# Deformable convolution, self-attention and routed expert feed-forward in one block

A Trainium2 kernel in raw Bass, and a series of changes to it. Each change is traced through the code, then its result is given.

The kernel processes eight chunks of four image rows. ScalarE copies the offsets out of PSUM and forms hat weights, VectorE builds a 7 × 7 stencil and multiplies shifted rows by it into a ring of seven `prod` buffers, and TensorE sums the products in `bank[3]`. Points that reach too far are handled on GpSimd (Pool): for each such point four gathers fill `got`, which is weighted and added into `fix`, and `collect` adds `fix` to the sampled sum. Attention, expert routing and a feed-forward with layer norms follow. The engines are ordered by explicit semaphores; Pool's own instructions count on `pool` through the `Own` helper, whose `base + n` must match the increments really made, branches not taken included.

## The inputs

The reference program's inputs, by name, type and shape:

~~~text
x: float32 [4, 32, 32, 128]
L0_conv_in_w: float32 [128, 128]
L0_conv_in_b: float32 [128]
L0_conv_out_w: float32 [128, 128]
L0_conv_out_b: float32 [128]
L0_conv_off_w: float32 [128, 144]
L0_conv_off_b: float32 [144]
L0_conv_mask_w: float32 [128, 72]
L0_conv_mask_b: float32 [72]
L0_conv_dw_k: float32 [128, 1, 3, 3]
L0_conv_bn_g: float32 [128]
L0_conv_bn_b: float32 [128]
L0_conv_bn_m: float32 [128]
L0_conv_bn_v: float32 [128]
L1_attn_W: float32 [128, 128]
L1_ffn_Wr: float32 [128, 8]
L1_ffn_br: float32 [8]
L1_ffn_W1: float32 [8, 128, 256]
L1_ffn_b1: float32 [8, 256]
L1_ffn_W2: float32 [8, 256, 128]
L1_ffn_b2: float32 [8, 128]
L1_ffn_gamma: float32 [128]
L1_ffn_beta: float32 [128]
~~~

## The kernel

This version passes the check below. Parts that the changes do not touch are left out, as marked.

~~~python
from contextlib import ExitStack
import concourse.bass as bass
from concourse import mybir
ALU = mybir.AluOpType
ACT = mybir.ActivationFunctionType
AX = mybir.AxisListType
F32 = mybir.dt.float32
I32 = mybir.dt.int32
U32 = mybir.dt.uint32
B, H, W, C = 4, 32, 32, 128
P = 128
G, PTS = 8, 9
CG = C // G
GP = G * PTS
REACH = 2
TAPS = 2 * REACH + 1
WIN = TAPS + 2
PAD = WIN // 2
HP, WP = H + 2 * PAD, W + 2 * PAD
ROWS = 4
CHUNKS = H // ROWS
CT = ROWS * P
TOK = H * W
TILES = TOK // P
HALF = CHUNKS // 2
SLOTS = ROWS * (HALF - 1) + ROWS + WIN - 1
STENCIL = WIN * WIN
PROD = 7
E = 8
FF = 256
FH = FF // P
CAPACITY = -(-B * TOK * 5 // (4 * E))
GN_EPS = BN_EPS = LN_EPS = 1e-5
GN_C = 4
SEGS = [0, 10, 20, 30, 40, STENCIL]
BIG_SHIFT = 4.0
class Own:
    def __init__(self, eng, sem):
        self.eng, self.sem, self.base, self.n, self.alone = eng, sem, 0, 0, None
    def __call__(self, ins):
        ins.then_inc(self.sem, 1)
        self.n += 1
        return ins
    def wait(self):
        self.eng.wait_ge(self.sem, self.base + self.n)
        if self.alone is not None:
            self.eng.sem_inc(self.alone, 1)
    def link(self, ins):
        self(ins)
        self.wait()
    def enter(self, i, per, at=None):
        self.saved = self.n if at is None else at
        self.base, self.n, self.per = i * per + self.saved, 0, per
    def leave(self, turns):
        assert self.n == self.per, (self.n, self.per)
        self.base, self.n = 0, self.saved + turns * self.per
def hybrid_block_kernel(nc, x, in_w, in_b, out_w, out_b, off_w, off_b, mask_w, mask_b, dw_k, bn_g, bn_b,
                        bn_m, bn_v, attn_w, wr, br, w1, b1, w2, b2, gamma, beta, out):
    padded = nc.dram_tensor("padded", (B, WP, HP, C), F32, kind="Internal").ap()
    with ExitStack() as ctx:
        def sb(name, shape, dt=F32):
            return ctx.enter_context(nc.sbuf_tensor(name, shape, dt))
        def sem(name):
            return ctx.enter_context(nc.semaphore(name))
        bank = [ctx.enter_context(nc.psum_tensor(f"bank{i}", [P, 512], F32)) for i in range(4)]
        pair = [ctx.enter_context(nc.psum_tensor(f"pair{i}", [P, 1024], F32)) for i in range(2)]
# ... lines 67 to 140 left out
        def reuse(n):
            at[0] += n
            assert at[0] <= WIN * SLOTS * C
            return over_shifted[:, at[0] - n:at[0]]
# ... lines 145 to 170 left out
        def flat_rows(q):
            return over_prod[:, q, :] if q < PROD else samp[:, :]
# ... lines 173 to 261 left out
        N_W = 19
        x_tiles = x.rearrange("n (k r) w c -> n (r w) k c", r=ROWS)
        out_tiles = out.rearrange("n (k r) w c -> n (r w) k c", r=ROWS)
        PIECE = 2 * ROWS
        PCS = H // PIECE
        N_PADS = B * (2 * PAD + 2)
        FIRST = ROWS + WIN - 1
        PIECES = [(0, FIRST)] + [(FIRST + ROWS * k, FIRST + ROWS * (k + 1)) for k in range(HALF - 1)]
        block = ctx.enter_context(nc.Block())
        @block.sync
        def _(sp):
# ... lines 273 to 289 left out
            def copies(i, r0, r1, s0):
                for d in range(WIN):
                    sp.dma_start(shifted[:, d, s0 * G:(s0 + r1 - r0) * G, :]
                                 .rearrange("p s c -> p (s c)"),
                                 padded[:, d:d + W, r0:r1, :].rearrange("n w y c -> n w (y c)")
                                 ).then_inc(copies_in, 16)
                sp.wait_ge(copies_in, 16 * WIN * (i + 1))
# ... lines 297 to 322 left out
            for q in range(2 * B):
                sp.wait_ge(res3_done, q + 1)
                sp.dma_start(out_tiles[q // 2][:, 4 * (q % 2):4 * (q % 2) + 4, :],
                             res[:, 4 * q:4 * q + 4, :]).then_inc(stored, 16)
            sp.wait_ge(stored, 16 * 2 * B)
        @block.scalar
        def _(sc):
# ... lines 330 to 335 left out
                     (br_sb[:, :], br.rearrange("(a n) -> a n", a=1))]
            for i, v in enumerate((in_b, out_b, gamma, beta)):
                loads.append((bias_rows[:, i, :], v.rearrange("(a n) -> a n", a=1)))
            for i, v in enumerate((bn_g, bn_b, bn_m, bn_v)):
                loads.append((bn_sb[:, i:i + 1], v.rearrange("(n a) -> n a", a=1)))
            for dst, src in loads:
                sc.dma_start(dst, src, allow_slow_non_contiguous=True).then_inc(w_in, 16)
            assert len(loads) == N_W
            for i in range(2 * B):
                sc.wait_ge(gn_in, i + 1)
                if i == 0:
                    sc.wait_ge(zeros_set, 2)
                n, h = i // 2, i % 2
                sc.activation(xg[:, 1 + 16 * h:17 + 16 * h, n, 1:W + 1],
                              bank[i % 4][:, :].rearrange("c (y w) -> c y w", w=W),
                              ACT.Copy).then_inc(xt_copied, 1)
            sc.wait_ge(xg_ready, B)
            for q in range(CHUNKS):
                sc.activation(flat_rows(q).rearrange("c (y n w) -> c y n w", y=ROWS, n=B),
                              xg[:, 1 + ROWS * q:1 + ROWS * (q + 1), :, 1:W + 1], ACT.Copy).then_inc(flat_done, 1)
            def prepare(k):
# ... lines 357 to 363 left out
                sc.activation(off[:, :, :], pair[0][:, :].rearrange("p (r o) -> p r o", r=ROWS)[:, :, 0:3 * GP],
                              ACT.Copy).then_inc(off_done, 1)
                sc.wait_ge(off_done, k + 1)
                sc.wait_ge(hats_used, k + 1)
                for t in range(TAPS):
# ... lines 369 to 371 left out
                        ACT.Abs, bias=tap_bias[:, t:t + 1]))
                own.wait()
                hf = hats[:, :, :, :].rearrange("p a g t -> p (a g t)")
                sc.activation(hf, hf, ACT.Relu, bias=tap_bias[:, TAPS:TAPS + 1], scale=-1.0).then_inc(hats_done, 1)
                sc.wait_ge(logits_done, k + 1)
                mf = mask[:, :, :].rearrange("p g q -> p (g q)")
                sc.activation(mf, mf, ACT.Exp).then_inc(exp_done, 1)
            def copy_out(k):
                sc.wait_ge(samp_tp, k + 1)
                sc.wait_ge(conv_out, k)
                sc.activation(samp_t[:, :, :, :].rearrange("c n r w -> c r n w"),
                              bank[2][:, :].rearrange("c (r n w) -> c r n w", r=ROWS, n=B),
                              ACT.Copy).then_inc(samp_t_done, 1)
            sc.wait_ge(fold_done, 1)
            sc.wait_ge(consts, 1)
            prepare(0)
            with sc.Fori(0, CHUNKS - 1) as k:
                own.enter(k, TAPS)
                prepare(k + 1)
# ... lines 391 to 393 left out
            def copy_t(i, done, out_sem, sums):
                sc.wait_ge(done, i + 1)
                n, h = i // 2, i % 2
                kw = {"accum_out": tok_sum[:, i:i + 1]} if sums else {}
                sc.activation(normed_t[:, n, h * 512:(h + 1) * 512], bank[i % 2][:, :], ACT.Copy, **kw
                              ).then_inc(out_sem, 1)
# ... lines 400 to 405 left out
            def exps(i, s):
                sc.wait_ge(max_done, i + 1)
                sc.activation(probs[:, s, :], pair[s][:, :], ACT.Exp, bias=neg_max[:, s:s + 1],
                              accum_out=den[:, s:s + 1]).then_inc(prob_done, 1)
            def half_probs(i):
                sc.wait_ge(probs_tp, 2 * i + 1)
                sc.activation(probs_t[:, 0:512], bank[0][:, :], ACT.Copy).then_inc(probs_t_a, 1)
# ... lines 413 to 435 left out
        def _(pe):
            pe.wait_ge(consts, 1)
            for i in range(2 * B):
                if i % 2 == 0:
                    pe.wait_ge(x_in[i // 2], 16)
                if i >= 4:
                    pe.wait_ge(xt_copied, i - 3)
                    pe.wait_ge(gn_in, i - 3)
                for t in range(4):
                    mm = pe.transpose(bank[i % 4][:, t * P:(t + 1) * P], res[:, 4 * i + t, :], ident[:, :])
                mm.then_inc(xt_done, 1)
            pe.wait_ge(w_in, 16 * N_W)
            pe.matmul(pair[0][:, 0:4 * C], ones[0:1, :], bias_rows[:, :, :].rearrange("a v c -> a (v c)"),
                      start=True, stop=True).then_inc(bias_mm, 1)
            pe.wait_ge(gn_in, 2 * B + 1)
            pe.matmul(pair[1][:, 0:B], group_mean[:, :], gn_mv[:, :, 0], start=True, stop=True).then_inc(gn_mm, 1)
            pe.wait_ge(gn_in, 2 * B + 2)
            pe.matmul(pair[1][:, 512:512 + B], group_mean[:, :], gn_v[:, 1, :], start=True, stop=True
                      ).then_inc(gn_mm, 1)
            for q in range(CHUNKS):
                pe.wait_ge(flat_done, q + 1)
                if q >= 2:
                    pe.wait_ge(proj_out, q - 1)
                for r in range(ROWS):
                    mm = pe.matmul(bank[q % 2][:, r * P:(r + 1) * P], flat_rows(q)[:, r * P:(r + 1) * P],
                                   in_w_sb[:, :], start=True, stop=True)
                mm.then_inc(proj_mm, 1)
            pe.sem_inc(prod_free, PROD)
            def offsets(k):
                pe.wait_ge(x1_done, k + 1)
                pe.wait_ge(fold_done, 1)
                pe.wait_ge(off_done, k)
                for r in range(ROWS):
                    o = pair[0][:, r * 256:r * 256 + 3 * GP]
                    pe.matmul(o, x1[:, r * P:(r + 1) * P], offmask_w[:, :], start=True, stop=False)
                    mm = pe.matmul(o, ones[0:1, :], offmask_b[:, :], start=False, stop=True)
                mm.then_inc(off_mm, 1)
            def count_far(k):
                pe.wait_ge(masks_done, k + 1)
                pe.wait_ge(far_done, k)
                pe.matmul(pair[1][:, 0:ROWS * GP], ones[:, :], far[:, :], start=True, stop=True).then_inc(far_mm, 1)
            def add_up(k, s):
                for d in range(SEGS[s], SEGS[s + 1]):
                    pe.wait_ge(prod_done, k * STENCIL + d + 1)
                    pe.matmul(bank[3][:, :], ident[:, :], prod[:, d % PROD, :, :].rearrange("p g c -> p (g c)"),
                              start=(d == 0), stop=(d == STENCIL - 1)).then_inc(prod_free, 1)
            def project(k):
                pe.wait_ge(samp_done, k + 1)
                for r in range(ROWS):
                    mm = pe.transpose(bank[2][:, r * P:(r + 1) * P], samp[:, r * P:(r + 1) * P], ident[:, :])
                mm.then_inc(samp_tp, 1)
                pe.wait_ge(samp_t_done, k + 1)
                pe.wait_ge(res1_done, k)
                for n in range(B):
                    mm = pe.matmul(bank[0][:, n * P:(n + 1) * P], samp_t[:, n, :, :].rearrange("c r w -> c (r w)"),
                                   out_w_sb[:, :], start=True, stop=True)
                mm.then_inc(conv_out, 1)
            pe.wait_ge(proj_out, CHUNKS)
            offsets(0)
            count_far(0)
            with pe.Fori(0, CHUNKS - 1) as k:
                add_up(k, 0)
# ... lines 498 to 507 left out
            def transposes(i, normed_sem, tp_sem, copied):
                pe.wait_ge(normed_sem, i // 2 + 1)
                if i >= 2:
                    pe.wait_ge(copied, i - 1)
                for t in range(4):
                    mm = pe.transpose(bank[i % 2][:, t * P:(t + 1) * P], normed[:, 4 * i + t, :], ident[:, :])
                mm.then_inc(tp_sem, 1)
# ... lines 515 to 523 left out
            def scores(i):
                n, t = divmod(i, TILES)
                if i == 0:
                    pe.wait_ge(keyed_done, 2 * B)
                if i >= 2:
                    pe.wait_ge(prob_done, i - 1)
                for h in range(2):
                    mm = pe.matmul(pair[i % 2][:, h * 512:(h + 1) * 512], keyed[:, n, t * P:(t + 1) * P],
                                   normed_t[:, n, h * 512:(h + 1) * 512], start=True, stop=True)
                mm.then_inc(score_mm, 1)
# ... lines 534 to 568 left out
            def up(q):
                n = q // 2
                if q % 2 == 0:
                    pe.wait_ge(experts_in[n], 96)
                for f in range(4):
                    i = 4 * q + f
                    if i >= 2:
                        pe.wait_ge(gelu_done, i - 1)
                    pe.matmul(bank[f % 2][:, :], w1_sel[:, 2 * n + f // 2, (f % 2) * P:(f % 2 + 1) * P],
                              normed_t[:, n, (q % 2) * 512:(q % 2 + 1) * 512], start=True, stop=True
                              ).then_inc(up_mm, 1)
# ... lines 580 to 601 left out
        def _(gp):
# ... lines 603 to 608 left out
            own.wait()
            own(gp.affine_select(out=ident[:, :], in_=ident[:, :], compare_op=ALU.not_equal, fill=1.0, base=0,
                                 pattern=[[-1, P]], channel_multiplier=1))
            gm = group_mean[:, :].rearrange("p (g j) -> p g j", j=GN_C)
            own.link(gp.affine_select(out=gm, in_=gm, compare_op=ALU.is_ge, fill=0.0, base=0,
                                      pattern=[[-GN_C, P // GN_C], [0, GN_C]], channel_multiplier=1))
            own.link(gp.affine_select(out=gm, in_=gm, compare_op=ALU.is_ge, fill=0.0, base=GN_C - 1,
                                      pattern=[[GN_C, P // GN_C], [0, GN_C]], channel_multiplier=-1))
            for t in range(TAPS):
                gp.memset(tap_bias[:, t:t + 1], float(REACH - t))
            gp.memset(tap_bias[:, TAPS:TAPS + 1], 1.0)
            own.link(gp.memset(neg_half[:, :], -0.5))
            own.link(gp.iota(rank[:, :], pattern=[[-1, E]], base=E, channel_multiplier=0,
                             allow_small_or_imprecise_dtypes=True))
            for n in range(B):
                own.link(gp.tensor_copy(cols4[:, n, :], ones[0:B, :])) if n == 0 else \
                    own.link(gp.tensor_copy(cols4[:, n, :], ones[0:B, :]))
            gp.affine_select(out=cols4[:, :, :], in_=cols4[:, :, :], compare_op=ALU.is_equal, fill=0.0, base=0,
                             pattern=[[-1, B], [0, P]], channel_multiplier=1).then_inc(consts, 1)
            for n in range(B):
                own.link(gp.iota(grid_i[32 * n:32 * n + 32, 0:GP].rearrange("p (g a b) -> p g a b", g=G, a=3),
                            pattern=[[0, G], [1, 3], [0, 3]], base=-1, channel_multiplier=1))
                own.link(gp.iota(part_i[32 * n:32 * n + 32, :], pattern=[[0, 1]],
                            base=(n * WP + PAD) * HP * G + PAD * G, channel_multiplier=0))
            own.link(gp.iota(grid_i[:, GP:2 * GP].rearrange("p (g a b) -> p g a b", g=G, a=3),
                        pattern=[[0, G], [0, 3], [1, 3]], base=-1, channel_multiplier=0))
            own.link(gp.iota(low_i[:, 0:GP].rearrange("p (g a) -> p g a", g=G),
                        pattern=[[1, G], [0, PTS]], base=0, channel_multiplier=0))
            own.link(gp.tensor_copy(grid[:, :], grid_i[:, :]))
            own.link(gp.tensor_copy(part_f[:, :], part_i[:, :]))
            own.link(gp.tensor_copy(cell0[:, :], low_i[:, 0:GP]))
            own.link(gp.tensor_scalar(cell0[:, :], cell0[:, :], part_f[:, 0:1], None, ALU.add))
            gp.wait_ge(bn_var, 1)
            gp.tensor_tensor(bn_fold[:, 3:4], bn_fold[:, 2:3], neg_half[:, 0:1], ALU.pow).then_inc(bn_rstd, 1)
            gp.wait_ge(gn_var, 1)
            gp.tensor_tensor(gn_v[:, 3, :], gn_v[:, 2, :], neg_half[:, 0:B], ALU.pow).then_inc(gn_rstd, 1)
            def wait(what, count):
                gp.wait_ge(what, count)
                gp.sem_inc(waited, 1)
            own.alone = waited
            gp.sem_inc(fix_done, 1)
            ROW_STEPS, POINT_STEPS = 32, 7
            for q in range(PCS):
                wait(padded_out[q], 16)
            wait(pads_out, 16 * N_PADS)
            start = own.n
            per_row = 1 + ROW_STEPS + GP * POINT_STEPS
            per_chunk = 1 + ROWS * per_row
            table = padded.rearrange("n w y (g c) -> (n w y g) c", g=G)
            with gp.Fori(0, CHUNKS) as k:
                wait(samp_done, k)
                own.base, own.n = k * per_chunk + start, 0
                own(gp.memset(fix[:, :, :], 0.0))
                wait(off_done, k + 1)
                wait(masks_done, k + 1)
                wait(far_done, k + 1)
                with gp.Fori(0, ROWS) as r:
                    row0 = k * per_chunk + (start + 1) + r * per_row
                    any_far = gp.value_load(far_rows[0:1, bass.ds(r, 1)], min_val=0, max_val=P * GP)
                    with gp.If(any_far > 0):
                        own.base, own.n = row0, 0
                        own(gp.tensor_copy(pos[:, :], off[:, bass.ds(r, 1), 0:2 * GP].rearrange("p r o -> p (r o)")))
                        own(gp.tensor_copy(far_m[:, :], mask_far[:, bass.ds(r * GP, GP)]))
                        own.wait()
                        own.link(gp.tensor_tensor(pos[:, :], pos[:, :], grid[:, :], ALU.add))
                        own.link(gp.tensor_scalar(pos[:, :], pos[:, :], 33.0, -2.0, ALU.min, ALU.max))
                        own.link(gp.tensor_copy(low_i[:, :], pos[:, :]))
                        own.link(gp.tensor_copy(low[:, :], low_i[:, :]))
                        own.link(gp.tensor_tensor(over[:, :], low[:, :], pos[:, :], ALU.subtract))
                        own.link(gp.tensor_scalar(over[:, :], over[:, :], 0.0, None, ALU.is_gt))
                        own.link(gp.tensor_tensor(low[:, :], low[:, :], over[:, :], ALU.subtract))
                        own.link(gp.tensor_tensor(frac[:, 1, :], pos[:, :], low[:, :], ALU.subtract))
# ... lines 681 to 690 left out
                        own.wait()
                        own.link(gp.tensor_scalar(inside[:, :, :], inside[:, :, :], 0.0, None, ALU.is_equal))
                        own.link(gp.tensor_tensor(frac[:, :, :], frac[:, :, :], inside[:, :, :], ALU.mult))
                        own(gp.tensor_scalar(corner[:, :, 0:GP], corner[:, :, 0:GP], float(HP * G), 0.0,
                                             ALU.mult, ALU.add))
                        own(gp.tensor_scalar(corner[:, :, GP:], corner[:, :, GP:], float(G), 0.0, ALU.mult, ALU.add))
                        own.wait()
                        for a in range(2):
                            own.link(gp.tensor_tensor(cell_f[:, :], corner[:, a, 0:GP], cell0[:, :], ALU.add))
                            own.link(gp.tensor_tensor(cell_t[:, :], far_m[:, :], frac[:, a, 0:GP], ALU.mult))
                            for b in range(2):
                                own(gp.tensor_tensor(cells[:, :, 2 * a + b], cell_f[:, :], corner[:, b, GP:], ALU.add))
                                own(gp.tensor_tensor(cell_w[:, :, 2 * a + b], cell_t[:, :], frac[:, b, GP:], ALU.mult))
                            own.wait()
                        assert own.n == ROW_STEPS, own.n
                        with gp.Fori(0, G) as g:
                            with gp.Fori(0, PTS) as q:
                                point = g * PTS + q
                                count = gp.value_load(far_count[0:1, bass.ds(r * GP + point, 1)], min_val=0, max_val=P)
                                own.base, own.n = row0 + (ROW_STEPS + point * POINT_STEPS), 0
                                with gp.If(count > 0):
                                    own(gp.tensor_copy(cell_now[:, :], cells[:, bass.ds(point, 1), :]
                                                       .rearrange("p a b -> p (a b)")))
                                    own(gp.tensor_copy(w_now[:, :], cell_w[:, bass.ds(point, 1), :]
                                                       .rearrange("p a b -> p (a b)")))
                                    own.wait()
                                    for a in range(4):
                                        gp.indirect_dma_start(
                                            out=got[:, a, :], out_offset=None, in_=table,
                                            in_offset=bass.IndirectOffsetOnAxis(ap=cell_now[:, a:a + 1], axis=0)
                                        ).then_inc(gathered, 16)
                                    gp.wait_ge(gathered, 64)
                                    gp.inc_swdge_sem([gathered], [64], mode="sub")
                                    own.link(gp.tensor_tensor(got[:, :, :], got[:, :, :],
                                                              w_now[:, :].unsqueeze(2).to_broadcast([P, 4, CG]), ALU.mult))
                                    to = fix[:, bass.ds(r * G + g, 1), :].rearrange("p a c -> p (a c)")
                                    for a in range(4):
                                        own.link(gp.tensor_tensor(to, to, got[:, a, :], ALU.add))
                                    assert own.n == POINT_STEPS
                                with gp.Else():
                                    gp.sem_inc(pool, POINT_STEPS)
                        gp.nop()
                    with gp.Else():
                        gp.sem_inc(pool, per_row - 1)
                    own.base, own.n = row0 + (per_row - 1), 0
                    own.link(gp.tensor_scalar(grid[:, GP:], grid[:, GP:], 1.0, 0.0, ALU.add, ALU.add))
                own.base, own.n = (k + 1) * per_chunk + start, 0
                own.wait()
                gp.sem_inc(fix_done, 1)
            own.base, own.n, own.alone = 0, start + CHUNKS * per_chunk, None
            for done, out_sem in ((var1, rstd1), (var2, rstd2)):
                for n in range(B):
                    gp.wait_ge(done, n + 1)
                    gp.tensor_tensor(rstd[:, n * TILES:(n + 1) * TILES], mv[:, n * TILES:(n + 1) * TILES, 1],
                                     neg_half[:, 0:TILES], ALU.pow).then_inc(out_sem, 1)
            for q in range(2 * B):
                gp.wait_ge(var3, q + 1)
                gp.tensor_tensor(rstd[:, 4 * q:4 * q + 4], mv[:, 4 * q:4 * q + 4, 1], neg_half[:, 0:4], ALU.pow
                                 ).then_inc(rstd3, 1)
        @block.vector
        def _(ve):
            own = Own(ve, dve)
            for i in range(2 * B):
                ve.wait_ge(xt_done, i + 1)
                ve.bn_stats(gn_stats[:, i // 2, i % 2, :], bank[i % 4][:, :]).then_inc(gn_in, 1)
            ve.wait_ge(gn_in, 2 * B)
            for n in range(B):
                last = ve.bn_aggr(gn_mv[:, n, :], gn_stats[:, n, :, :].rearrange("p a b -> p (a b)"))
            last.then_inc(gn_in, 1)
            ve.wait_ge(w_in, 16 * N_W)
            for src, dst in ((off_raw, offmask_w), (off_b_raw, offmask_b)):
                own(ve.tensor_copy(dst[:, 0:2 * GP].rearrange("p (a g) -> p a g", a=2),
                                   src[:, :].rearrange("p (g a) -> p a g", a=2)))
            ve.tensor_scalar(bn_fold[:, 2:3], bn_sb[:, 3:4], BN_EPS, None, ALU.add).then_inc(bn_var, 1)
            ve.wait_ge(bias_mm, 1)
            own(ve.tensor_copy(bias_all[:, :, :].rearrange("p v c -> p (v c)"), pair[0][:, 0:4 * C]))
# ... lines 767 to 769 left out
            own.link(ve.tensor_tensor(gn_v[:, 2, :], gn_v[:, 2, :], gn_v[:, 2, :], ALU.mult))
            ve.tensor_tensor(gn_v[:, 1, :], gn_v[:, 2, :], gn_mv[:, :, 1], ALU.add).then_inc(gn_in, 1)
            ve.wait_ge(gn_mm, 2)
            ve.tensor_scalar(gn_v[:, 2, :], pair[1][:, 512:512 + B], GN_EPS, None, ALU.add).then_inc(gn_var, 1)
            ve.wait_ge(bn_rstd, 1)
            own.link(ve.tensor_tensor(bn_fold[:, 0:1], bn_sb[:, 0:1], bn_fold[:, 3:4], ALU.mult))
            own.link(ve.tensor_tensor(bn_fold[:, 1:2], bn_sb[:, 2:3], bn_fold[:, 0:1], ALU.mult))
            own.link(ve.tensor_tensor(bn_fold[:, 1:2], bn_sb[:, 1:2], bn_fold[:, 1:2], ALU.subtract))
            ve.tensor_scalar(bn_fold[:, 0:2], bn_fold[:, 0:2], 0.5, None, ALU.mult).then_inc(fold_done, 1)
            ve.wait_ge(gn_rstd, 1)
            ve.wait_ge(xt_copied, 2 * B)
# ... lines 781 to 789 left out
            def convolve(k):
                for t in range(9):
                    src = xg_rows[:, bass.ds((k * ROWS + t // 3) * B, ROWS * B), t % 3:t % 3 + W]
                    if t == 0:
                        own.link(ve.tensor_scalar(conv[:, :, :], src, dw_sb[:, 0:1], None, ALU.mult))
                    elif t < 8:
                        own.link(ve.scalar_tensor_tensor(conv[:, :, :], src, dw_sb[:, t:t + 1], conv[:, :, :],
                                                         ALU.mult, ALU.add))
                    else:
                        ve.scalar_tensor_tensor(conv[:, :, :], src, dw_sb[:, t:t + 1], conv[:, :, :],
                                                ALU.mult, ALU.add).then_inc(conv_done, 1)
            def finish_silu(k):
                ve.wait_ge(gate_done, k + 1)
                ve.scalar_tensor_tensor(x1[:, :], gate[:, :], 1.0, conv[:, :, :].rearrange("c a w -> c (a w)"),
                                        ALU.add, ALU.mult).then_inc(x1_done, 1)
            def mask_logits(k):
                ve.wait_ge(off_done, k + 1)
                own(ve.tensor_tensor(far_xy[:, :, :], off[:, :, 0:2 * GP], off[:, :, 0:2 * GP], ALU.mult))
                lg = off[:, :, 2 * GP:].rearrange("p r (g q) -> p r g q", g=G)
# ... lines 809 to 817 left out
                own.wait()
                own.link(ve.tensor_scalar(far[:, :], far[:, :], float(REACH) ** 2, None, ALU.is_gt))
            def masks(k):
                mf = mask[:, :, :].rearrange("p g q -> p (g q)")
# ... lines 822 to 830 left out
                own(ve.tensor_tensor(hats[:, 1, :, :], hats[:, 1, :, :],
                                     mask_near[:, :].unsqueeze(2).to_broadcast([P, ROWS * GP, TAPS]), ALU.mult))
                ve.wait_ge(far_mm, k + 1)
                own(ve.tensor_copy(far_count[:, :], pair[1][0:1, 0:ROWS * GP]))
                own.link(ve.tensor_reduce(far_rows_f[:, :],
                                          pair[1][0:1, 0:ROWS * GP].rearrange("p (r o) -> p r o", r=ROWS),
                                          AX.X, ALU.add))
                ve.tensor_copy(far_rows[:, :], far_rows_f[:, :]).then_inc(far_done, 1)
            def stencils(k):
                ve.wait_ge(prod_done, k * STENCIL)
                own.link(ve.memset(stencil[:, :, :, :], 0.0))
                hx = hats[:, 0, :, :].rearrange("p (g q) t -> p g q t", q=PTS)
                hy = hats[:, 1, :, :].rearrange("p (g q) t -> p g q t", q=PTS)
                for q in range(PTS):
                    kx, ky = q // 3, q % 3
                    full = [P, ROWS * G, TAPS, TAPS]
                    own(ve.tensor_tensor(outer[:, :, :, :], hy[:, :, q, :].unsqueeze(3).to_broadcast(full),
                                         hx[:, :, q, :].unsqueeze(2).to_broadcast(full), ALU.mult))
                    own.wait()
                    to = stencil[:, :, ky:ky + TAPS, kx:kx + TAPS]
                    own.link(ve.tensor_tensor(to, to, outer[:, :, :, :], ALU.add))
                ve.sem_inc(hats_used, 1)
            def products(k, s):
                if s == 0:
                    ve.wait_ge(rows_ready, k + 1)
                for d in range(SEGS[s], SEGS[s + 1]):
                    dy, dx = divmod(d, WIN)
                    ve.wait_ge(prod_free, k * STENCIL + d + 1)
                    ins = ve.tensor_tensor(prod[:, d % PROD, :, :],
                                           shifted[:, dx, bass.ds(((k % HALF) * ROWS + dy) * G, ROWS * G), :],
                                           stencil[:, :, dy, dx].unsqueeze(2).to_broadcast([P, ROWS * G, CG]), ALU.mult)
                    ins.then_inc(prod_done, 1)
            def collect(k):
                ve.wait_ge(prod_free, k * STENCIL + STENCIL + PROD)
                ve.sem_inc(rows_used, 1)
                ve.wait_ge(fix_done, k + 2)
                ve.tensor_tensor(samp[:, :], bank[3][:, :], fix[:, :, :].rearrange("p g c -> p (g c)"), ALU.add
                                 ).then_inc(samp_done, 1)
            def residual(k):
                ve.wait_ge(conv_out, k + 1)
                to = res[:, :, :].rearrange("p (n k) c -> p n k c", n=B)[:, :, bass.ds(k, 1), :] \
                    .rearrange("p n k c -> p n (k c)")
                ve.tensor_tensor(to, bank[0][:, :].rearrange("p (n c) -> p n c", n=B), to, ALU.add
                                 ).then_inc(res1_done, 1)
                ve.wait_ge(res1_done, k + 1)
                own.link(ve.tensor_tensor(to, to, bias_all[:, 1:2, :].to_broadcast([P, B, C]), ALU.add))
            own.wait()
# ... lines 878 to 904 left out
            def normalise(n, src, done, rstd_sem, normed_sem):
# ... lines 906 to 911 left out
                v = mv[:, n * TILES:(n + 1) * TILES, 1]
                ve.tensor_scalar(v, v, LN_EPS, None, ALU.add).then_inc(done, 1)
                ve.wait_ge(rstd_sem, n + 1)
                for t in range(n * TILES, (n + 1) * TILES):
# ... lines 916 to 920 left out
            def maxima(i, s):
                ve.wait_ge(score_mm, i + 1)
                ve.tensor_reduce(neg_max[:, s:s + 1], pair[s][:, :], AX.X, ALU.max, negate=True).then_inc(max_done, 1)
            def half_probs(i):
                ve.wait_ge(probs_tp, 2 * i + 2)
                ve.tensor_copy(probs_t[:, 512:1024], bank[1][:, :]).then_inc(probs_t_v, 1)
            def add_mix(i, s):
                ve.wait_ge(prob_done, i + 1)
                own(ve.reciprocal(rden[:, s:s + 1], den[:, s:s + 1]))
                ve.wait_ge(mix_mm, i + 1)
                own.wait()
                to = res[:, bass.ds(i, 1), :].rearrange("p a c -> p (a c)")
                ve.scalar_tensor_tensor(to, bank[2][:, 0:C], rden[:, s:s + 1], to, ALU.mult, ALU.add
                                        ).then_inc(res2_done, 1)
# ... lines 935 to 950 left out
            own.link(ve.tensor_reduce(tok_mean[:, :], tok_sum[:, :].rearrange("p (n h) -> p n h", h=2), AX.X, ALU.add))
            ve.tensor_scalar(tok_mean[:, :], tok_mean[:, :], 1.0 / TOK, None, ALU.mult).then_inc(mean_done, 1)
            ve.wait_ge(logit_mm, 1)
            own.link(ve.tensor_copy(route[:, 3, :], bank[2][0:B, 0:E]))
# ... lines 955 to 959 left out
            own.link(ve.reciprocal(route_s[:, 2:3], route_s[:, 1:2]))
            ve.tensor_scalar(route[:, 2, :], route[:, 1, :], route_s[:, 2:3], None, ALU.mult).then_inc(routing_done, 1)
            ve.wait_ge(load_mm, 1)
            own.link(ve.tensor_scalar(route[:, 6, :], bank[2][0:B, 0:E], float(TOK), float(CAPACITY), ALU.mult, ALU.max))
# ... lines 964 to 973 left out
            for j in range(2):
# ... lines 975 to 978 left out
                own.link(ve.tensor_reduce(route_s[:, 12 + j:13 + j], route[:, 13, :], AX.X, ALU.max))
                own.link(ve.tensor_scalar(route[:, 10 + j, :], rank[:, :], route_s[:, 12 + j:13 + j], None, ALU.is_equal))
                own.link(ve.tensor_scalar(route_i[:, j:j + 1], route_s[:, 12 + j:13 + j], -1.0, float(E),
                                          ALU.mult, ALU.add))
# ... lines 983 to 985 left out
            ve.wait_ge(r_exp, 3)
            own.link(ve.tensor_scalar(route_s[:, 10:11], route_s[:, 9:10], 1.0, None, ALU.add))
            own.link(ve.reciprocal(route_s[:, 10:11], route_s[:, 10:11]))
            own.link(ve.tensor_tensor(route_s[:, 11:12], route_s[:, 9:10], route_s[:, 10:11], ALU.mult))
            own.link(ve.tensor_scalar(route[:, 14, :], route[:, 11, :], route_s[:, 11:12], None, ALU.mult))
            own.link(ve.scalar_tensor_tensor(route[:, 12, :], route[:, 10, :], route_s[:, 10:11], route[:, 14, :],
                                             ALU.mult, ALU.add))
# ... lines 993 to 997 left out
            ve.tensor_copy(dense_t[:, :, :].rearrange("e n t -> e (n t)"), bank[3][0:E, :]).then_inc(spread_done, 1)
            for q in range(2 * B):
                if q % 2 == 0:
                    n = q // 2
                    ve.wait_ge(experts_in[n], 96)
                    for j in range(2):
                        last = ve.tensor_scalar(w2_sel[:, 2 * n + j, :, :], w2_sel[:, 2 * n + j, :, :],
                                                weight_all[:, n, j:j + 1], None, ALU.mult)
                    last.then_inc(w2_scaled, 1)
                if q >= 1:
                    ve.wait_ge(res3_done, q)
                for t in range(4):
                    ve.wait_ge(down_mm, 4 * q + t + 1)
                    ve.tensor_tensor(y_new[:, t, :], bank[2 + t % 2][:, 0:C], normed[:, 4 * q + t, :], ALU.add
                                     ).then_inc(y_done, 1)
                    ve.wait_ge(y_done, 4 * q + t + 1)
                    own(ve.bn_stats(stats[:, t, :], y_new[:, t, :]))
                own.wait()
                for t in range(4):
                    own(ve.bn_aggr(mv[:, 4 * q + t, :], stats[:, t, :]))
                own.wait()
                v = mv[:, 4 * q:4 * q + 4, 1]
                ve.tensor_scalar(v, v, LN_EPS, None, ALU.add).then_inc(var3, 1)
                ve.wait_ge(rstd3, q + 1)
                for t in range(4):
# ... lines 1023 to 1029 left out
                own.wait()
                ve.tensor_tensor(to, to, y_new[:, :, :], ALU.add).then_inc(res3_done, 1)
_INS = ['x', 'L0_conv_in_w', 'L0_conv_in_b', 'L0_conv_out_w', 'L0_conv_out_b', 'L0_conv_off_w', 'L0_conv_off_b',
        'L0_conv_mask_w', 'L0_conv_mask_b', 'L0_conv_dw_k', 'L0_conv_bn_g', 'L0_conv_bn_b', 'L0_conv_bn_m',
        'L0_conv_bn_v', 'L1_attn_W', 'L1_ffn_Wr', 'L1_ffn_br', 'L1_ffn_W1', 'L1_ffn_b1', 'L1_ffn_W2', 'L1_ffn_b2',
        'L1_ffn_gamma', 'L1_ffn_beta']
_OUTS = [((B, H, W, C), 'float32')]
def kernel(**inputs):
# ... lines 1038 to 1043 left out
    for name in _INS:
        a = _np.ascontiguousarray(inputs[name])
        arrays[f"in_{name}_dram"] = a
        args.append(nc.dram_tensor(f"in_{name}_dram", a.shape, _mybir.dt.from_np(a.dtype), kind="ExternalInput").ap())
    for i, (shape, dtype) in enumerate(_OUTS):
        dt = _mybir.dt.from_np(_np.dtype(dtype))
        args.append(nc.dram_tensor(f"out_{i}_dram", shape, dt, kind="ExternalOutput").ap())
# ... lines 1051 to 1055 left out
~~~

## The check

Each version is built for the chip and then run in the instruction-level simulator with its race detector on. The run must end, and the outputs must be finite and agree with the reference within bounds. A version can fail by a data race (a PSUM bank conflict among them), a semaphore race, a deadlock, NaN or inf, wrong values, a read of memory that it has not written, or a refusal by the build. The simulator fills memory that was never written with NaN and refuses most reads of bytes that still belong to an earlier tile.

## Change 1, to the kernel above

~~~diff
--- before.py
+++ after.py
@@ -342,7 +342,7 @@
                 sc.dma_start(dst, src, allow_slow_non_contiguous=True).then_inc(w_in, 16)
             assert len(loads) == N_W
             for i in range(2 * B):
-                sc.wait_ge(gn_in, i + 1)
+                sc.wait_ge(xt_done, i + 1)
                 if i == 0:
                     sc.wait_ge(zeros_set, 2)
                 n, h = i // 2, i % 2
@@ -626,17 +626,19 @@
             gp.affine_select(out=cols4[:, :, :], in_=cols4[:, :, :], compare_op=ALU.is_equal, fill=0.0, base=0,
                              pattern=[[-1, B], [0, P]], channel_multiplier=1).then_inc(consts, 1)
             for n in range(B):
-                own.link(gp.iota(grid_i[32 * n:32 * n + 32, 0:GP].rearrange("p (g a b) -> p g a b", g=G, a=3),
+                own(gp.iota(grid_i[32 * n:32 * n + 32, 0:GP].rearrange("p (g a b) -> p g a b", g=G, a=3),
                             pattern=[[0, G], [1, 3], [0, 3]], base=-1, channel_multiplier=1))
-                own.link(gp.iota(part_i[32 * n:32 * n + 32, :], pattern=[[0, 1]],
+                own(gp.iota(part_i[32 * n:32 * n + 32, :], pattern=[[0, 1]],
                             base=(n * WP + PAD) * HP * G + PAD * G, channel_multiplier=0))
-            own.link(gp.iota(grid_i[:, GP:2 * GP].rearrange("p (g a b) -> p g a b", g=G, a=3),
+            own(gp.iota(grid_i[:, GP:2 * GP].rearrange("p (g a b) -> p g a b", g=G, a=3),
                         pattern=[[0, G], [0, 3], [1, 3]], base=-1, channel_multiplier=0))
-            own.link(gp.iota(low_i[:, 0:GP].rearrange("p (g a) -> p g a", g=G),
+            own(gp.iota(low_i[:, 0:GP].rearrange("p (g a) -> p g a", g=G),
                         pattern=[[1, G], [0, PTS]], base=0, channel_multiplier=0))
-            own.link(gp.tensor_copy(grid[:, :], grid_i[:, :]))
-            own.link(gp.tensor_copy(part_f[:, :], part_i[:, :]))
-            own.link(gp.tensor_copy(cell0[:, :], low_i[:, 0:GP]))
+            own.wait()
+            own(gp.tensor_copy(grid[:, :], grid_i[:, :]))
+            own(gp.tensor_copy(part_f[:, :], part_i[:, :]))
+            own(gp.tensor_copy(cell0[:, :], low_i[:, 0:GP]))
+            own.wait()
             own.link(gp.tensor_scalar(cell0[:, :], cell0[:, :], part_f[:, 0:1], None, ALU.add))
             gp.wait_ge(bn_var, 1)
             gp.tensor_tensor(bn_fold[:, 3:4], bn_fold[:, 2:3], neg_half[:, 0:1], ALU.pow).then_inc(bn_rstd, 1)
@@ -701,13 +703,14 @@
                             for b in range(2):
                                 own(gp.tensor_tensor(cells[:, :, 2 * a + b], cell_f[:, :], corner[:, b, GP:], ALU.add))
                                 own(gp.tensor_tensor(cell_w[:, :, 2 * a + b], cell_t[:, :], frac[:, b, GP:], ALU.mult))
-                            own.wait()
+                        own.wait()
                         assert own.n == ROW_STEPS, own.n
                         with gp.Fori(0, G) as g:
                             with gp.Fori(0, PTS) as q:
                                 point = g * PTS + q
                                 count = gp.value_load(far_count[0:1, bass.ds(r * GP + point, 1)], min_val=0, max_val=P)
                                 own.base, own.n = row0 + (ROW_STEPS + point * POINT_STEPS), 0
+                                trips = (k * ROWS + r) * GP + point
                                 with gp.If(count > 0):
                                     own(gp.tensor_copy(cell_now[:, :], cells[:, bass.ds(point, 1), :]
                                                        .rearrange("p a b -> p (a b)")))
@@ -719,8 +722,7 @@
                                             out=got[:, a, :], out_offset=None, in_=table,
                                             in_offset=bass.IndirectOffsetOnAxis(ap=cell_now[:, a:a + 1], axis=0)
                                         ).then_inc(gathered, 16)
-                                    gp.wait_ge(gathered, 64)
-                                    gp.inc_swdge_sem([gathered], [64], mode="sub")
+                                    wait(gathered, trips * 64 + 64)
                                     own.link(gp.tensor_tensor(got[:, :, :], got[:, :, :],
                                                               w_now[:, :].unsqueeze(2).to_broadcast([P, 4, CG]), ALU.mult))
                                     to = fix[:, bass.ds(r * G + g, 1), :].rearrange("p a c -> p (a c)")
@@ -729,9 +731,11 @@
                                     assert own.n == POINT_STEPS
                                 with gp.Else():
                                     gp.sem_inc(pool, POINT_STEPS)
+                                    gp.sem_inc(gathered, 64)
                         gp.nop()
                     with gp.Else():
                         gp.sem_inc(pool, per_row - 1)
+                        gp.sem_inc(gathered, 64 * GP)
                     own.base, own.n = row0 + (per_row - 1), 0
                     own.link(gp.tensor_scalar(grid[:, GP:], grid[:, GP:], 1.0, 0.0, ALU.add, ALU.add))
                 own.base, own.n = (k + 1) * per_chunk + start, 0
@@ -837,7 +841,6 @@
                                           AX.X, ALU.add))
                 ve.tensor_copy(far_rows[:, :], far_rows_f[:, :]).then_inc(far_done, 1)
             def stencils(k):
-                ve.wait_ge(prod_done, k * STENCIL)
                 own.link(ve.memset(stencil[:, :, :, :], 0.0))
                 hx = hats[:, 0, :, :].rearrange("p (g q) t -> p g q t", q=PTS)
                 hy = hats[:, 1, :, :].rearrange("p (g q) t -> p g q t", q=PTS)
@@ -1004,8 +1007,6 @@
                         last = ve.tensor_scalar(w2_sel[:, 2 * n + j, :, :], w2_sel[:, 2 * n + j, :, :],
                                                 weight_all[:, n, j:j + 1], None, ALU.mult)
                     last.then_inc(w2_scaled, 1)
-                if q >= 1:
-                    ve.wait_ge(res3_done, q)
                 for t in range(4):
                     ve.wait_ge(down_mm, 4 * q + t + 1)
                     ve.tensor_tensor(y_new[:, t, :], bank[2 + t % 2][:, 0:C], normed[:, 4 * q + t, :], ALU.add
~~~

The change retargets a scalar wait to `xt_done`, groups several `own.wait()` calls, replaces the subtraction on `gathered` with a running count, and drops waits in `stencils` and before the `y_new` writes. Two things are to be checked: whether `gathered` reaches `trips * 64 + 64` only once that point's four gathers have landed, and whether earlier readers of `cell_f`, `cell_t`, `stencil` and `y_new` finish before each rewrite.

A point taken adds 4 × 16 = 64 to `gathered`, a skipped point 64, a skipped row `64 * GP`. The count is therefore `trips * 64` when a point's gathers are issued, and `trips * 64 + 64` needs all four landed. As a sum, that count is right. The rewrites are weaker: the second `a` pass writes `cell_f` with no wait after the adds that read it, and `stencils` and the `y_new` loop no longer count `prod_done` or `res3_done`.

The break comes earlier, in the constants. The slice `iota`s are now issued by `own(...)` with no wait between them. A Q7 core takes sixteen partitions counted from the instruction's first, so at n = 1 core 0 writes partitions 32-47 of `part_i`. The Trainium skill's GPSIMD page says consecutive Pool instructions are no barrier between cores. Core 2 has no share in any slice, reaches `grid_i[:, GP:2 * GP]` at once and writes partitions 32-47 beside core 0, a hazard whatever the bytes. ScalarE's new overlap with VectorE on `bank[0]` needs `xt_done`, behind transposes that wait for `consts`.

Verdict: it fails with a data race.

Result: the version failed with a data race.

~~~text
RaceCondition: Serialization hazard (Pool instruction with Q7 core 0 writing SBUF partitions 32-47 then Pool instruction with Q7 core 2 writing SBUF partitions 32-47): the earlier instruction is Pool instruction #30 and engine Pool is only synchronized with Pool instructions through #25 when the current instruction issues; two Q7 cores both reading, or both writing, the same 16 SBUF partitions at the same time can corrupt data and hang the Pool engine (seen on trn2 hardware). Make the Pool engine wait for the earlier instruction's completion before it issues the current one.
Earlier instruction:
I-2317 :  PL Iota out=[dt.int32@part_i_set+32:[[1, 32], [1, 1]]] pattern=[[0, 1]] base=12488 channel_multiplier=0  update:S[pool]++1
Current instruction:
[cut]
~~~

## Change 2, to the kernel above

~~~diff
--- before.py
+++ after.py
@@ -36,15 +36,13 @@
 BIG_SHIFT = 4.0
 class Own:
     def __init__(self, eng, sem):
-        self.eng, self.sem, self.base, self.n, self.alone = eng, sem, 0, 0, None
+        self.eng, self.sem, self.base, self.n = eng, sem, 0, 0
     def __call__(self, ins):
         ins.then_inc(self.sem, 1)
         self.n += 1
         return ins
     def wait(self):
         self.eng.wait_ge(self.sem, self.base + self.n)
-        if self.alone is not None:
-            self.eng.sem_inc(self.alone, 1)
     def link(self, ins):
         self(ins)
         self.wait()
~~~

The change removes the `alone` field from `Own.__init__` and the increment of `waited` that followed each `own.wait()` on the GpSimd engine after `own.alone = waited`. Two things are to be checked: whether each `own.wait()` in the `gp.Fori` and `gp.If` bodies still builds and holds back what follows without that `sem_inc`, and whether no remaining code depends on the `waited` increments that `Own.wait` made.

`Own.wait` keeps `self.eng.wait_ge(self.sem, self.base + self.n)`. The Trainium skill's VectorE page lists a wait and a semaphore op among the instructions that the sequencer handles alone, so the wait needs no increment behind it. What follows on Pool, be it a loop edge, an `If` end or `gp.sem_inc(fix_done, 1)`, is held until `pool` reaches the count. The counts stay right: the removed increment went to `waited`, while `pool` still gets 1 per `own(...)`, 7 per skipped point and 536 per skipped row. `own.alone = waited` and the later `None` set an attribute that no method of `Own` reads, so the build is untouched.

From `Own.wait`, `waited` rose once per wait executed after `own.alone = waited`, and many of those stand inside `gp.If(any_far > 0)` and `gp.If(count > 0)`. The `Else` branches level `pool` alone, so the total on `waited` followed the data, and no printed line waits on it. The helper `wait(what, count)` still increments it. VectorE's `Own(ve, dve)` starts with no `alone` and emitted nothing there. Both places hold.

Verdict: it passes the check.

Result: the version passed the check.

## Change 3, to the kernel above

~~~diff
--- before.py
+++ after.py
@@ -378,7 +378,6 @@
                 sc.activation(mf, mf, ACT.Exp).then_inc(exp_done, 1)
             def copy_out(k):
                 sc.wait_ge(samp_tp, k + 1)
-                sc.wait_ge(conv_out, k)
                 sc.activation(samp_t[:, :, :, :].rearrange("c n r w -> c r n w"),
                               bank[2][:, :].rearrange("c (r n w) -> c r n w", r=ROWS, n=B),
                               ACT.Copy).then_inc(samp_t_done, 1)
@@ -464,7 +463,8 @@
             def offsets(k):
                 pe.wait_ge(x1_done, k + 1)
                 pe.wait_ge(fold_done, 1)
-                pe.wait_ge(off_done, k)
+                if not isinstance(k, int) or k > 0:
+                    pe.wait_ge(off_done, k)
                 for r in range(ROWS):
                     o = pair[0][:, r * 256:r * 256 + 3 * GP]
                     pe.matmul(o, x1[:, r * P:(r + 1) * P], offmask_w[:, :], start=True, stop=False)
@@ -472,7 +472,8 @@
                 mm.then_inc(off_mm, 1)
             def count_far(k):
                 pe.wait_ge(masks_done, k + 1)
-                pe.wait_ge(far_done, k)
+                if not isinstance(k, int) or k > 0:
+                    pe.wait_ge(far_done, k)
                 pe.matmul(pair[1][:, 0:ROWS * GP], ones[:, :], far[:, :], start=True, stop=True).then_inc(far_mm, 1)
             def add_up(k, s):
                 for d in range(SEGS[s], SEGS[s + 1]):
@@ -485,7 +486,6 @@
                     mm = pe.transpose(bank[2][:, r * P:(r + 1) * P], samp[:, r * P:(r + 1) * P], ident[:, :])
                 mm.then_inc(samp_tp, 1)
                 pe.wait_ge(samp_t_done, k + 1)
-                pe.wait_ge(res1_done, k)
                 for n in range(B):
                     mm = pe.matmul(bank[0][:, n * P:(n + 1) * P], samp_t[:, n, :, :].rearrange("c r w -> c (r w)"),
                                    out_w_sb[:, :], start=True, stop=True)
@@ -663,7 +663,7 @@
                 wait(masks_done, k + 1)
                 wait(far_done, k + 1)
                 with gp.Fori(0, ROWS) as r:
-                    row0 = k * per_chunk + (start + 1) + r * per_row
+                    row0 = k * per_chunk + start + r * per_row
                     any_far = gp.value_load(far_rows[0:1, bass.ds(r, 1)], min_val=0, max_val=P * GP)
                     with gp.If(any_far > 0):
                         own.base, own.n = row0, 0
@@ -734,9 +734,11 @@
                         gp.sem_inc(pool, per_row - 1)
                     own.base, own.n = row0 + (per_row - 1), 0
                     own.link(gp.tensor_scalar(grid[:, GP:], grid[:, GP:], 1.0, 0.0, ALU.add, ALU.add))
-                own.base, own.n = (k + 1) * per_chunk + start, 0
+                own.base, own.n = k * per_chunk + (start + ROWS * per_row), 0
                 own.wait()
                 gp.sem_inc(fix_done, 1)
+                wait(samp_done, k + 1)
+                own.link(gp.memset(fix[:, :, :], 0.0))
             own.base, own.n, own.alone = 0, start + CHUNKS * per_chunk, None
             for done, out_sem in ((var1, rstd1), (var2, rstd2)):
                 for n in range(B):
@@ -837,7 +839,8 @@
                                           AX.X, ALU.add))
                 ve.tensor_copy(far_rows[:, :], far_rows_f[:, :]).then_inc(far_done, 1)
             def stencils(k):
-                ve.wait_ge(prod_done, k * STENCIL)
+                if not isinstance(k, int) or k > 0:
+                    ve.wait_ge(prod_done, k * STENCIL)
                 own.link(ve.memset(stencil[:, :, :, :], 0.0))
                 hx = hats[:, 0, :, :].rearrange("p (g q) t -> p g q t", q=PTS)
                 hy = hats[:, 1, :, :].rearrange("p (g q) t -> p g q t", q=PTS)
~~~

The change drops the `conv_out` and `res1_done` waits, guards waits for a zero `k`, moves `row0` down by one, and adds a clearing of `fix` at each chunk's end. Two things are to be checked: whether `row0` and `per_chunk` match the `pool` increments actually made per chunk, both memsets included, and whether `residual` has finished reading `bank[0]` before `project` rewrites it.

`per_row` is 1 + 32 + 72 × 7 = 537 and `per_chunk` is 1 + 4 × 537 = 2149. One pass now increments `pool` for the opening memset, four rows and the closing memset: 2150. The opening memset is still there, yet `row0` no longer has its `+ 1`. In chunk 0 the count before row r is start + 1 + 537r, one above `row0`.

In a row with far points the two copies bring `pool` to `row0` + 3. The add into `pos` is the increment to `row0` + 4, but its `own.link` waits for `row0` + 3, which the copies meet without it. The `gp.tensor_scalar(pos[:, :], pos[:, :], 33.0, -2.0, ALU.min, ALU.max)` behind it is issued and reads `pos` with the add not known to be complete.

At `bank[0]` the dropped wait asks for zero at k = 0, and `project(0)` needs `samp_done`, hence `collect(0)`, hence `fix_done` at 2, which Pool gives only after chunk 0's rows. The closing memset, whose link waits for start + 2149, is a second short wait that lies behind those rows. The read of `pos` races.

Verdict: it fails with a data race.

Result: the version failed with a data race.

~~~text
RaceCondition: Single-core race (core 0)
READ(pos) without proper synchronization with prior op WRITE(pos) which is Pool instruction #47, but this READ is only synchronized with Pool instructions through #46.
Prior Instruction I-2413 :  PL TensorTensor out=[dt.float32@pos_set:[[144, 128], [1, 144]]] in=[dt.float32@pos_set:[[144, 128], [1, 144]], dt.float32@grid_set:[[144, 128], [1, 144]]] op=AluOpType.add  update:S[pool]++1
Current Instruction I-2418 :  PL TensorScalarPtr out=[dt.float32@pos_set:[[144, 128], [1, 144]]] in=[dt.float32@pos_set:[[144, 128], [1, 144]], 33, -2] op0=AluOpType.min reverse0=False op1=AluOpType.max reverse1=False apply_transpose=False is_tensor_scalar_addr=False is_scalar_tensor_tensor=False is_tensor_tensor_scan=False negate_second_output=False  update:S[pool]++1
~~~

## Change 4, to the kernel above

~~~diff
--- before.py
+++ after.py
@@ -342,7 +342,7 @@
                 sc.dma_start(dst, src, allow_slow_non_contiguous=True).then_inc(w_in, 16)
             assert len(loads) == N_W
             for i in range(2 * B):
-                sc.wait_ge(gn_in, i + 1)
+                sc.wait_ge(xt_done, i + 1)
                 if i == 0:
                     sc.wait_ge(zeros_set, 2)
                 n, h = i // 2, i % 2
@@ -701,13 +701,14 @@
                             for b in range(2):
                                 own(gp.tensor_tensor(cells[:, :, 2 * a + b], cell_f[:, :], corner[:, b, GP:], ALU.add))
                                 own(gp.tensor_tensor(cell_w[:, :, 2 * a + b], cell_t[:, :], frac[:, b, GP:], ALU.mult))
-                            own.wait()
+                        own.wait()
                         assert own.n == ROW_STEPS, own.n
                         with gp.Fori(0, G) as g:
                             with gp.Fori(0, PTS) as q:
                                 point = g * PTS + q
                                 count = gp.value_load(far_count[0:1, bass.ds(r * GP + point, 1)], min_val=0, max_val=P)
                                 own.base, own.n = row0 + (ROW_STEPS + point * POINT_STEPS), 0
+                                trips = (k * ROWS + r) * GP + point
                                 with gp.If(count > 0):
                                     own(gp.tensor_copy(cell_now[:, :], cells[:, bass.ds(point, 1), :]
                                                        .rearrange("p a b -> p (a b)")))
@@ -729,9 +730,11 @@
                                     assert own.n == POINT_STEPS
                                 with gp.Else():
                                     gp.sem_inc(pool, POINT_STEPS)
+                                    gp.sem_inc(gathered, 64)
                         gp.nop()
                     with gp.Else():
                         gp.sem_inc(pool, per_row - 1)
+                        gp.sem_inc(gathered, 64 * GP)
                     own.base, own.n = row0 + (per_row - 1), 0
                     own.link(gp.tensor_scalar(grid[:, GP:], grid[:, GP:], 1.0, 0.0, ALU.add, ALU.add))
                 own.base, own.n = (k + 1) * per_chunk + start, 0
~~~

The change points a scalar wait at `xt_done`, moves one `own.wait()` out of the `a` loop, defines `trips`, and adds `gathered` increments to both `Else` branches, keeping the wait for 64 and the subtraction. Two things are to be checked: whether `gp.wait_ge(gathered, 64)` proves that the current gathers into `got` have landed, and whether `cell_f` and `cell_t` are fully read before the second pass rewrites them.

A skipped point now adds 64 to `gathered` and a skipped row adds 64 × 72 = 4608, but the wait still asks for 64 and the subtraction still removes only a taken point's own 64. After anything skipped, `gp.wait_ge(gathered, 64)` no longer proves that the current gathers into `got` have landed. The second place is open as well: after the a = 0 adds that read `cell_f`, the a = 1 pass writes `cell_f` with no wait between.

Both lie in Pool's row loop, behind `wait(far_done, k + 1)`. That needs `far_mm`, which PE reaches after waiting for `flat_done`, and ScalarE makes those copies after its eight `xg` copies.

Those eight copies are where it breaks. `xt_done` at 1 releases VectorE's `bn_stats`, which reads `bank[i % 4]`, and now also ScalarE's `activation`, which reads the same bank. `gn_in` made ScalarE follow `bn_stats`; nothing does now. The Trainium skill's PSUM page states that two engines on one bank and quadrant collide, reads against reads included. At i = 0 both read all of `bank[0]` unordered.

Verdict: it fails with a data race.

Result: the version failed with a data race.

~~~text
PsumBankConflict: PSUM bank conflict (core 0): Activation READ(bank0) and the earlier DVE READ(bank0) both use PSUM bank 0, partitions 0-31, and nothing orders them: the earlier instruction is DVE instruction #1 and engine Activation is only synchronized with DVE instructions through #0. Two engines may not access one 2048-byte PSUM bank within the same 32-partition quadrant at the same time, reads included and whether or not their bytes overlap (here partitions 0-127 on DVE and 0-127 on Activation): the bank is one single-ported RAM per partition and the hardware does not arbitrate. On trn2 the NEFF runs to completion and NRT reports TRAINIUM_NC_ERROR_TYPE_PSUM_COLLISION (NRT_EXEC_COMPLETED_WITH_ERR, code 1004), a colliding read can return corrupted data and a colliding Activation or DVE write is mostly dropped; measured for every pairing of a PE write, an Activation read or write and a DVE read or write in one block, clean across quadrants and across banks. Order the two with a semaphore wait, or put them on different banks. (neuron-cc's scheduler fences such pairs, in a pass concourse does not run; Tile serializes the accesses to each PSUM bank.)
[cut]
~~~

## Change 5, to the kernel above

~~~diff
--- before.py
+++ after.py
@@ -734,9 +734,11 @@
                         gp.sem_inc(pool, per_row - 1)
                     own.base, own.n = row0 + (per_row - 1), 0
                     own.link(gp.tensor_scalar(grid[:, GP:], grid[:, GP:], 1.0, 0.0, ALU.add, ALU.add))
-                own.base, own.n = (k + 1) * per_chunk + start, 0
+                own.base, own.n = k * per_chunk + (start + ROWS * per_row), 0
                 own.wait()
                 gp.sem_inc(fix_done, 1)
+                wait(samp_done, k + 1)
+                own.link(gp.memset(fix[:, :, :], 0.0))
             own.base, own.n, own.alone = 0, start + CHUNKS * per_chunk, None
             for done, out_sem in ((var1, rstd1), (var2, rstd2)):
                 for n in range(B):
~~~

The change adds a wait on `samp_done` and a second memset of `fix` at each chunk's end, and rewrites the base of the chunk's closing `own.wait()`. Two things are to be checked: whether `per_chunk` equals the `pool` increments of one pass with both memsets counted, and whether the `own.wait()` before `fix_done` covers every `pool` instruction of the chunk that writes `fix`.

`per_row` is 537, so `per_chunk` = 1 + 4 × 537 = 2149. One pass now makes 1 + 2148 increments on `pool` before `fix_done` and one more for the closing memset: 2150. The constant counts one memset only, so in the second chunk `row0` is one short and its waits pass one instruction early.

The closing base in chunk 0 is start + 2148, while `pool` reaches start + 2149. The wait before `fix_done` is one short, yet the fourth row's `own.link` on `grid` has already waited for start + 2149, which covers every write to `fix`. The new memset is increment start + 2150. Its `own.link` waits for base + 1 = start + 2149, a count reached before it was issued, so the link holds nothing back.

The loop turns. `wait(samp_done, k)` at k = 1 is already met, and the opening memset of `fix` is issued with the closing memset not known to be complete: two unordered writes of `fix`. Both write zeros, so this pair alone would not spoil a value on the chip.

Verdict: it fails with a data race.

Result: the version failed with a data race.

~~~text
RaceCondition: Single-core race (core 0)
WRITE(fix) without proper synchronization with prior op WRITE(fix) which is Pool instruction #91, but this WRITE is only synchronized with Pool instructions through #90.
Prior Instruction I-2668 :  PL Memset out=[dt.float32@fix_set:[[512, 128], [1, 512]]] mode=Const constant=0  update:S[pool]++1
Current Instruction I-2364 :  PL Memset out=[dt.float32@fix_set:[[512, 128], [1, 512]]] mode=Const constant=0  update:S[pool]++1
~~~
